# A change to a kernel

A Trainium2 kernel in raw Bass. Each change is traced through the code before it is run; then its result is given, and at the end why.

## The inputs

From the reference program:

~~~python
kernel_name = 'mk_flamingo_gated_d2_seqx_r4_af06a6'
~~~

The reference program's inputs, by name, type and shape:

~~~text
x: float32 [2, 1024, 256]
ctx_2048: float32 [2, 77, 512]
mask_BxS2_if0: int32 [2, 77]
g_xattn: float32 [2]
g_ffn: float32 [2]
L0_xattn_W_in: float32 [256, 256]
L0_xattn_b_in: float32 [256]
L0_xattn_g_res: float32 [256]
L0_xattn_g_init: float32 [512]
L0_ffn_Wr: float32 [256, 8]
L0_ffn_br: float32 [8]
L0_ffn_W1: float32 [8, 256, 1024]
L0_ffn_b1: float32 [8, 1024]
L0_ffn_W2: float32 [8, 1024, 256]
L0_ffn_b2: float32 [8, 256]
L1_xattn_w_qkv: float32 [768, 256]
L1_xattn_w_proj: float32 [256, 256]
L1_xattn_b_proj: float32 [256]
L1_ffn_gate_w: float32 [32, 256]
L1_ffn_w1: float32 [32, 256, 192]
L1_ffn_w3: float32 [32, 256, 192]
L1_ffn_w2: float32 [32, 192, 256]
L1_ffn_e_bias: float32 [32]
~~~

## The kernel

This version passes the check below. Parts that the changes do not touch are left out, as marked.

~~~python
from contextlib import ExitStack, contextmanager
import numpy as np
import concourse.bass as bass
from concourse import mybir
F32 = mybir.dt.float32
BF16 = mybir.dt.bfloat16
F16 = mybir.dt.float16
U32 = mybir.dt.uint32
I32 = mybir.dt.int32
ALU = mybir.AluOpType
ACT = mybir.ActivationFunctionType
AX = mybir.AxisListType
P = 128
B, S, D = 2, 1024, 256
DK = D // P
NTOK = B * S
NTILE = NTOK // P
TPB = S // P
CL, CD = 77, 512
# ... lines 20 to 29 left out
NGRP = B * HEADS // GH
# ... lines 31 to 34 left out
XCH = 4
CNTB, DEPB = 4, 3
QROWS = len(QB) * HD
AROWS = QROWS + 3
LN_EPS = 1e-5
RMS_EPS = 1e-5
# ... lines 41 to 80 left out
def moments(ch, nc, stats, n, mean, var, ve, tmp, eps):
    v = nc.vector
    v.tensor_tensor(tmp[0], stats[:, :, 1], stats[:, :, 4], ALU.add)
    v.tensor_tensor(tmp[1], stats[:, :, 1], stats[:, :, 4], ALU.subtract)
    ch(v.tensor_tensor(tmp[2], stats[:, :, 2], stats[:, :, 5], ALU.add))
    v.tensor_scalar(mean, tmp[0], 0.5, None, ALU.mult)
    ch(v.tensor_tensor(tmp[3], tmp[1], tmp[1], ALU.mult))
    ch(v.tensor_scalar(tmp[2], tmp[2], 1.0 / n, None, ALU.mult))
    ch(v.scalar_tensor_tensor(var, tmp[3], 0.25, tmp[2], ALU.mult, ALU.add))
    ch(v.tensor_scalar(ve, var, eps, None, ALU.add))
def make_env(nc, ctx, a, out):
    e = Memory()
    e.nc, e.a, e.out = nc, a, out
    def sb(name, shape, dt=F32):
        return ctx.enter_context(nc.sbuf_tensor(name, shape, dt))
# ... lines 96 to 100 left out
    e.w0_in, e.w13_early, e.w13_in, e.w2_in = (ctx.enter_context(nc.semaphore(n)) for n in ("w0_in", "w13_early", "w13_in", "w2_in"))
# ... lines 102 to 110 left out
    e.stats = sb("stats", [P, NTILE, 6])
    e.mean = sb("mean", [P, NTILE])
    e.rstd = sb("rstd", [P, NTILE])
    e.shift = sb("shift", [P, NTILE])
    e.var = sb("var", [P, NTILE])
    e.ve = sb("ve", [P, NTILE])
    e.std = sb("std", [P, NTILE])
    e.tmp = sb("ln_tmp", [P, 4, NTILE])
# ... lines 119 to 131 left out
    e.ps = ctx.enter_context(nc.psum_tensor("ps", [P, 8, HB], F32))
# ... lines 133 to 135 left out
    e.y = [dram("y0", [NTOK * K0 + P, D]), dram("y1", [NT1 * P, D])]
    e.qp = dram("q_parts", [3, D, NTOK], BF16)
    e.kp = dram("k_parts", [3, D, B, KEYS], BF16)
    def carve(off, shape, dt=F32, base=e.arena):
        n = int(np.prod(shape))
        words = n * (2 if dt in (BF16, F16) else 4) // 4
        v = base[:].rearrange("p a b -> p (a b)") if len(base.shape) == 3 else base[:]
        v = v[:, off // 4: off // 4 + words]
        if dt != F32:
            v = v.bitcast(dt)
        if len(shape) == 2:
            v = v.rearrange("p (a b) -> p a b", b=shape[1])
        if len(shape) == 3:
            v = v.rearrange("p (a b c) -> p a b c", b=shape[1], c=shape[2])
        if len(shape) == 4:
            v = v.rearrange("p (a b c d) -> p a b c d", b=shape[1], c=shape[2], d=shape[3])
        return v
    e.carve = carve
    e.w1 = carve(W1_0, [2, DK, H0])
    e.w2 = carve(W2_0, [E0, HK0, D])
    e.w13 = carve(0, [E1, DK, 2 * I1])
    e.w2b = carve(W2_1, [E1, 2, D])
    e.raw = Memory()
    e.raw.wqkv = carve(RAW0, [6, D])
    e.raw.wproj = carve(RAW0 + 6 * D * 4, [DK, D])
    e.raw.gate = carve(RAW0 + (6 + DK) * D * 4, [D])
    e.raw.b1 = carve(RAW0 + (7 + DK) * D * 4, [P])
    o = e.b2_at = ARENA0_END
    e.b2bc = carve(o, [E0, D]); o += E0 * D * 4
    e.wqkv_at = o
    e.wqkvT = carve(o, [DK, 3 * D]); o += DK * 3 * D * 4
    e.ctx = carve(o, [B, CD])[0:CL]; o += B * CD * 4
    e.b1T = carve(o, [E0 * HK0]); o += E0 * HK0 * 4
    e.wr = carve(o, [DK, E0]); o += DK * E0 * 4
    e.br = carve(o, [E0]); o += E0 * 4
    e.free0 = o
    e.dep = carve(o, [B, D]); o += B * D * 4
    e.plug = carve(o, [NTOK], BF16); o += NTOK * 2
    e.winT = carve(o, [DK, D]); o += DK * D * 4
    e.free1 = o
    o = TOP
    e.wprojT = carve(o, [DK, D]); o += DK * D * 4
    e.bproj = carve(o, [D]); o += D * 4
    e.gateT = carve(o, [DK, E1])
    return e
def prepare(e):
    nc, a, ps = e.nc, e.a, e.ps
    sem = e.sem
    ctx_in, win_in, gates_in = sem("ctx_in"), sem("win_in"), sem("gates_in")
    e.small_in = sem("small_in")
    x_in = [sem(f"x_in{c}") for c in range(XCH)]
    patch_consts, ident_set, decay_set = sem("patch_consts"), sem("ident_set"), sem("decay_set")
    tr_raw, tr_done = sem("prep_tr_raw"), sem("prep_tr_done")
    pool_step, dve_step = sem("prep_pool_step"), sem("prep_dve_step")
    var_ready, std_ready = sem("prep_var"), sem("prep_std")
    u_ready, lens_ready, bidx_raw = sem("u_ready"), sem("lens_ready"), sem("bidx_raw")
    begun_ready = sem("begun_ready")
    room = [[e.arena, e.free1, TOP], [e.scr, 0, NTILE * D * 4], [e.small, 0, P * 4]]
    def buf(shape, dt=F32):
        size = int(np.prod(shape)) * (2 if dt == BF16 else 4)
        for part in room:
            if part[1] + size <= part[2]:
                part[1] += size
                return e.carve(part[1] - size, shape, dt, base=part[0])
        raise ValueError("no room for " + str(shape))
    u = buf([B, D])[0:CL]
    win = buf([DK, D])
    ginit = buf([D])[0:CL]; gres = buf([DK]); g4 = buf([4])
    tri = buf([CL])[0:CL]
    earlier = buf([CL])[0:CL]
    ones = buf([CL])[0:CL]
    tdec = buf([CL])[0:CL]
    lens_i = buf([B]).bitcast(I32)[0:CL]; lens = buf([B])[0:CL]; lens_bc = buf([B, CL])[0:CL]
    BC = B * CL
    bidx = buf([BC + B])[0:CL]
    copies = buf([B])[0:CL]; inside = buf([B])[0:CL]; counts = buf([B])[0:CL]
    counts_bc = buf([B, CL], BF16)[0:CL]
    cs = buf([B, 6])[0:CL]; cm = buf([8, B])[0:CL]
    begun = e.ysb[:].rearrange("p a b -> p (a b)").bitcast(BF16).rearrange("p (b t) -> p b t", b=B)[0:CL]
    iota_t = e.xg[:].rearrange("p a b -> p (a b)")[0:CL, 0:S]
    NTR, BIB, TRB = 3, CNTB, 0
    N_CTX, N_WIN = 3, 3
    wrap = ps[0:CL, BIB + 1, 0:BC + B]
    same = ps[0:CL, TRB, 0:BC].rearrange("p (b q) -> p b q", b=B)
    turn = []
    for dk in range(DK):
        for et in range(DK):
            turn.append((win[:, et, dk * P:(dk + 1) * P], P, e.winT[:, dk, et * P:(et + 1) * P], gres[:, dk:dk + 1]))
    dt = float(-np.log(-np.expm1(np.float32(-PATCH_EPS)).astype(np.float32)).astype(np.float32))
    bcoef = float(np.exp(np.float32(-PATCH_EPS)))
    decay = [bcoef * float(np.exp(-dt * k)) for k in range(CL)]
    decay = [w for w in decay if np.float32(w) > 0]
    with nc.Block() as block:
        @block.sync
# ... lines 230 to 244 stand in the diff
                (e.bin[0:CL, :], a["L0_xattn_b_in"].partition_broadcast(CL)),
            ):
                load(dst, src, win_in)
        @block.gpsimd
        def _(pool):
            ch = Chain(pool, pool_step)
            g = nc.gpsimd
            g.memset(ones, 1.0)
            g.memset(tri, 1.0)
            ch(g.memset(earlier, 1.0))
            g.affine_select(out=tri, in_=tri, compare_op=ALU.is_ge, fill=0.0, base=0, pattern=[[1, CL]], channel_multiplier=-1)
            g.affine_select(out=earlier, in_=earlier, compare_op=ALU.is_gt, fill=0.0, base=0, pattern=[[-1, CL]], channel_multiplier=1)
            g.iota(iota_t, pattern=[[1, S]], base=0, channel_multiplier=0, allow_small_or_imprecise_dtypes=True)
            g.drain().then_inc(patch_consts, 1)
            g.memset(e.ident[:], 0.0)
            ch(g.memset(tdec, 0.0))
            g.affine_select(out=e.ident[:], in_=e.ident[:], compare_op=ALU.not_equal, fill=1.0, base=0, pattern=[[-1, P]], channel_multiplier=1).then_inc(ident_set, 1)
            for k, w in enumerate(decay):
                ch(g.affine_select(out=tdec, in_=tdec, compare_op=ALU.not_equal, fill=w, base=-k, pattern=[[1, CL]], channel_multiplier=-1))
            pool.sem_inc(decay_set, 1)
            g.memset(e.identb[:], 0.0)
            g.memset(e.not_earlier[:], 0.0)
            g.memset(e.token_u[:], 0)
            ch(g.memset(e.onesb[:], 1.0))
            g.affine_select(out=e.identb[:], in_=e.identb[:], compare_op=ALU.not_equal, fill=1.0, base=0, pattern=[[-1, P]], channel_multiplier=1)
            g.affine_select(out=e.not_earlier[:], in_=e.not_earlier[:], compare_op=ALU.is_gt, fill=-1.0, base=0, pattern=[[1, P]], channel_multiplier=-1)
            g.iota(e.iota[:], pattern=[[1, P]], base=0, channel_multiplier=0, allow_small_or_imprecise_dtypes=True)
            g.iota(e.iota_p[:], pattern=[[0, 1]], base=0, channel_multiplier=1, allow_small_or_imprecise_dtypes=True)
        @block.tensor
        def _(pe):
            def turns(first, end):
                for n in range(first, end):
                    src, rows = turn[n][0:2]
                    if n >= NTR:
                        pe.wait_ge(tr_done, n - NTR + 1)
                    nc.tensor.transpose(ps[:, TRB + n % NTR, 0:rows], src, e.ident[0:rows, 0:rows]).then_inc(tr_raw, 1)
            pe.wait_ge(lens_ready, B)
# ... lines 282 to 290 stand in the diff
            for b in range(B):
# ... lines 292 to 297 stand in the diff
                for n in range(first, end):
                    rows, dst, scale = turn[n][1:]
                    act.wait_ge(tr_raw, n + 1)
                    if scale is None:
                        nc.scalar.activation(dst, ps[:, TRB + n % NTR, 0:rows], ACT.Copy).then_inc(tr_done, 1)
                    else:
# ... lines 304 to 335 stand in the diff
            ch(v.tensor_reduce(copies, same, AX.X, ALU.add))
            ch(v.scalar_tensor_tensor(counts, copies, 0.0, inside, ALU.is_equal, ALU.mult))
# ... lines 338 to 367 stand in the diff
        (e.wr, a["L0_ffn_Wr"].rearrange("(k p) e -> p k e", p=P)),
        (e.br, a["L0_ffn_br"].partition_broadcast(P)),
        (raw.wqkv, a["L1_xattn_w_qkv"].rearrange("(k p) d -> p k d", p=P)),
        (raw.wproj, a["L1_xattn_w_proj"].rearrange("(k p) d -> p k d", p=P)),
        (raw.gate[0:E1, :], a["L1_ffn_gate_w"]),
        (raw.b1[0:E0 * HK0, :], a["L0_ffn_b1"].rearrange("e (k p) -> (e k) p", p=P)),
        (e.ebias[:], a["L1_ffn_e_bias"].partition_broadcast(P)),
        (e.bproj, a["L1_xattn_b_proj"].partition_broadcast(P)),
    ):
        eng.dma_start(dst, src, allow_slow_non_contiguous=True).then_inc(e.small_in, 16)
N_SMALL = 8
W2_EARLY = 5
def load_w2_first(e, eng, ex):
    eng.dma_start(e.w2[:, ex], e.a["L0_ffn_W2"][ex].rearrange("(k p) d -> p k d", p=P)).then_inc(e.w0_in, 16)
def load_b2(e, eng):
    eng.dma_start(e.b2bc, e.a["L0_ffn_b2"].rearrange("e d -> (e d)").partition_broadcast(P).rearrange("p (e d) -> p e d", d=D)).then_inc(e.w0_in, 16)
def later_turns(e):
    turn, raw = [], e.raw
    for dk in range(DK):
        for et in range(6):
            turn.append((raw.wqkv[:, et, dk * P:(dk + 1) * P], P, e.wqkvT[:, dk, et * P:(et + 1) * P]))
        for et in range(DK):
            turn.append((raw.wproj[:, et, dk * P:(dk + 1) * P], P, e.wprojT[:, dk, et * P:(et + 1) * P]))
        turn.append((raw.gate[0:E1, dk * P:(dk + 1) * P], E1, e.gateT[:, dk, :]))
    turn.append((raw.b1[0:E0 * HK0, :], E0 * HK0, e.b1T))
    return turn
def depool_mixer(e):
    nc, ps, sem = e.nc, e.ps, e.sem
    xn_ready, xT_raw, xT_ready = sem("mix_xn_ready"), sem("mix_xT_raw"), sem("mix_xT_ready")
    mixed_raw, x_new = sem("mix_raw"), sem("mix_x_new")
    oh_ready, step, dep_taken = sem("mix_oh_ready"), sem("mix_step"), sem("mix_dep_taken")
    U = 4
    LAG = 3
    xn = e.carve(0, [U, D], base=e.scr)
    xT = e.carve(U * D * 4, [U, DK, P], base=e.scr)
    oh = e.carve(2 * U * D * 4, [U, P], base=e.scr)
    with nc.Block() as block:
        @block.sync
        def _(sp):
            load_small(e, sp)
            for ex in range(W2_EARLY):
                load_w2_first(e, sp, ex)
        @block.vector
        def _(dve):
            v = nc.vector
            ch = Chain(dve, step)
            v.tensor_tensor(e.dep[0:CL], ps[0:CL, DEPB, :].rearrange("p (b d) -> p b d", b=B), e.bin[0:CL].unsqueeze(1).broadcast_to([CL, B, D]), ALU.add).then_inc(dep_taken, 1)
            for b in range(B):
                ch(v.tensor_scalar(e.plug[0:CL, b * S:(b + 1) * S], ps[0:CL, CNTB + 2 * b:CNTB + 2 * b + 2, :].rearrange("p a b -> p (a b)"), -1.0, 0.0, ALU.add, ALU.max))
            def patch(i):
                v.tensor_scalar(oh[0:CL, i % U, :], e.plug[0:CL, i * P:(i + 1) * P], e.iota_p[0:CL, :], None, ALU.is_equal).then_inc(oh_ready, 1)
            for i in range(U):
                patch(i)
            for i in range(NTILE + 1):
                if i < NTILE:
                    dve.wait_ge(mixed_raw, i + 1)
                    v.scalar_tensor_tensor(e.x[:, i, :], ps[:, U + i % U, 0:D], e.tg[:, 0:1], e.x[:, i, :], ALU.mult, ALU.add).then_inc(x_new, 1)
                if i + U < NTILE:
                    patch(i + U)
                if i >= 1:
                    dve.wait_ge(x_new, i)
                    v.bn_stats(e.stats[:, i - 1, :], e.x[:, i - 1, :])
        @block.tensor
        def _(pe):
            for i in range(NTILE + LAG):
                if i < NTILE:
                    pe.wait_ge(xn_ready, i + 1)
                    if i == DEPB:
                        pe.wait_ge(dep_taken, 1)
                    if i >= U:
                        pe.wait_ge(xT_ready, i - U + 1)
                    for k in range(DK):
                        last = nc.tensor.transpose(ps[:, i % U, k * P:(k + 1) * P], xn[:, i % U, k * P:(k + 1) * P], e.ident[:])
                    last.then_inc(xT_raw, 1)
                if i >= LAG:
                    j = i - LAG
                    pe.wait_ge(xT_ready, j + 1)
                    pe.wait_ge(oh_ready, j + 1)
                    if j >= U:
                        pe.wait_ge(x_new, j - U + 1)
# ... lines 448 to 451 left out
        def _(act):
            for i in range(NTILE + 2):
                if i < NTILE:
                    if i >= U:
                        act.wait_ge(xT_raw, i - U + 1)
                    nc.scalar.activation(xn[:, i % U, :], e.x[:, i, :], ACT.Identity, scale=e.rstd[:, i:i + 1], bias=e.shift[:, i:i + 1]).then_inc(xn_ready, 1)
# ... lines 458 to 463 left out
def router(e, layer):
    nc, ps, sem = e.nc, e.ps, e.sem
# ... lines 466 to 470 left out
    var_ready, std_ready, rstd_ready = (sem(nm + n) for n in ("var", "std", "rstd"))
# ... lines 472 to 476 left out
    with nc.Block() as block:
        @block.vector
        def _(dve):
            v = nc.vector
            ch = Chain(dve, step)
            moments(ch, nc, e.stats, D, e.mean[:], e.var[:], e.ve[:], [e.tmp[:, n, :] for n in range(4)], LN_EPS)
            v.engine_nop().then_inc(var_ready, 1)
            dve.wait_ge(std_ready, 1)
            ch(v.reciprocal(e.rstd[:], e.std[:]))
            v.scalar_tensor_tensor(e.shift[:], e.mean[:], -1.0, e.rstd[:], ALU.mult, ALU.mult).then_inc(rstd_ready, 1)
            if layer == 0:
                dve.wait_ge(e.small_in, 16 * N_SMALL)
            for i in range(NTILE):
                dve.wait_ge(lg_raw, i + 1)
                if layer == 0:
                    v.tensor_tensor(e.logits[:, i, :], ps[:, U + i % U, 0:ne], e.br, ALU.add).then_inc(lg_done, 1)
# ... lines 493 to 495 left out
        def _(act):
            def norm(i):
# ... lines 498 to 500 left out
                nc.scalar.activation(xn[:, i % R, :], e.x[:, i, :], ACT.Identity, scale=e.rstd[:, i:i + 1], bias=e.shift[:, i:i + 1]).then_inc(xn_ready, 1)
            act.wait_ge(var_ready, 1)
            nc.scalar.activation(e.std[:], e.ve[:], ACT.Sqrt).then_inc(std_ready, 1)
# ... lines 504 to 539 left out
def route(e, layer):
    nc, ps, sem = e.nc, e.ps, e.sem
# ... lines 542 to 548 left out
    TRB, NTR = 4, 3
# ... lines 550 to 571 left out
    tiles_i = buf([ne]).bitcast(I32); tiles = buf([ne]); upto = buf([ne]); start = buf([ne]); below = buf([ne])
# ... lines 573 to 591 left out
    with nc.Block() as block:
# ... lines 593 to 610 left out
        def _(act):
            for n, (src, rows, dst) in enumerate(turn):
                act.wait_ge(tr_raw, n + 1)
                nc.scalar.activation(dst, ps[:, TRB + n % NTR, 0:rows], ACT.Copy).then_inc(tr_done, 1)
# ... lines 615 to 636 left out
        def _(dve):
            v = nc.vector
            ch = Chain(dve, step)
            if layer == 1:
                v.engine_nop().then_inc(act_in, 1)
                dve.wait_ge(act_out, 1)
                ch(v.tensor_scalar(sig, sig, 1.0, None, ALU.add))
                ch(v.reciprocal(sig, sig))
                ch(v.tensor_tensor(sel, sig, e.ebias[:].unsqueeze(1).broadcast_to([P, NTILE, ne]), ALU.add))
# ... lines 646 to 651 left out
            if layer == 0:
                ch(v.tensor_tensor(w, top[:, :, 0:kk], bc(top[:, :, 0], kk), ALU.subtract))
                v.engine_nop().then_inc(act_in, 1)
# ... lines 655 to 658 left out
            for k in range(1, kk - 1):
                ch(v.tensor_tensor(maskb, maskb if k > 1 else chosen[:, 0], chosen[:, k], ALU.add))
            v.tensor_tensor(maskb, maskb if kk > 2 else chosen[:, 0], chosen[:, kk - 1], ALU.add).then_inc(mask_ready, 1)
            if layer == 0:
                dve.wait_ge(act_out, 1)
                ch(v.tensor_reduce(tot, w, AX.X, ALU.add))
                ch(v.reciprocal(tot, tot))
                ch(v.scalar_tensor_tensor(e.gate[:, :, 0:kk], w, e.tg[:, 2:3], bc(tot, kk), ALU.mult, ALU.mult))
# ... lines 667 to 670 left out
            ch(v.tensor_tensor_scan(flat(upto_i), flat(carry), flat(place), 0.0, ALU.mult, ALU.add))
            ch(v.tensor_scalar(tiles_i, upto_i[:, :, NTILE - 1], float(P - 1), None, ALU.add))
            ch(v.tensor_scalar(tiles_i, tiles_i, 7, None, ALU.logical_shift_right))
            v.memset(below, 1.0)
            ch(v.tensor_copy(tiles, tiles_i))
            ch(v.tensor_tensor_scan(upto, below, tiles, 0.0, ALU.mult, ALU.add))
            ch(v.tensor_tensor(start, upto, tiles, ALU.subtract))
            ch(v.tensor_tensor(place, ps[:, 0, 0:N].rearrange("p (i e) -> p i e", e=ne), upto_i.rearrange("p e i -> p i e"), ALU.add))
            ch(v.scalar_tensor_tensor(place, start.unsqueeze(1).broadcast_to([P, NTILE, ne]), float(P), place, ALU.mult, ALU.add))
            for k in range(kk):
                ch(v.tensor_tensor(work, chosen[:, k], place, ALU.mult))
                ch(v.tensor_reduce(slot[:, :, k], work, AX.X, ALU.add))
# ... lines 683 to 687 left out
            ch(v.tensor_scalar(minus_part, part_i, -1.0, None, ALU.mult))
            v.engine_nop().then_inc(parts_ready, 1)
# ... lines 690 to 693 left out
            for t in range(TURNS):
# ... lines 695 to 698 left out
                for u in range(WA[t % 2], W):
                    v.tensor_scalar(row_is[t % 2][:, u, :], e.iota[:], pf[:, q + u:q + u + 1], rf[:, q + u:q + u + 1], ALU.is_equal, ALU.mult).then_inc(col_ready, 1)
            ch(v.tensor_scalar(below, upto, e.iota_p[:], None, ALU.is_le))
            ch(v.tensor_reduce(first, below, AX.X, ALU.add))
# ... lines 703 to 705 left out
            if layer == 0:
                v.tensor_scalar(none, row, 0.0, spare, ALU.is_equal, ALU.mult)
            ch(v.tensor_scalar(row_i, row, -1.0, None, ALU.add))
            if layer == 0:
                v.scalar_tensor_tensor(e.row_u[:], none, -1.0, row, ALU.add, ALU.add)
# ... lines 711 to 714 left out
        def _(pe):
            for n, (src, rows, dst) in enumerate(turn):
                if n >= NTR:
                    pe.wait_ge(tr_done, n - NTR + 1)
                nc.tensor.transpose(ps[:, TRB + n % NTR, 0:rows], src, e.ident[0:rows, 0:rows]).then_inc(tr_raw, 1)
# ... lines 720 to 774 left out
def experts0(e):
    nc, ps, sem = e.nc, e.ps, e.sem
# ... lines 777 to 791 left out
    with nc.Block() as block:
# ... lines 793 to 856 left out
        def _(dve):
            v = nc.vector
            def out(j, r, turn, fresh):
# ... lines 860 to 864 left out
                v.tensor_tensor(e.ysb[:, r, :], ps[:, YB + r % 2, 0:D], e.b2bc[:, ex, :], ALU.add).then_inc(y_ready, 1)
# ... lines 866 to 869 left out
            def body(j, r, turn, first, last):
# ... lines 871 to 874 left out
                for k in range(HALF, HK0):
                    v.tensor_scalar(hT[:, r % 2, k, :], chunk(r, k), e.b1T[:, bass.ds(ex * HK0 + k, 1)], 0.0, ALU.add, ALU.max).then_inc(high_ready, 1)
# ... lines 877 to 885 left out
def experts1(e):
    nc, ps, sem = e.nc, e.ps, e.sem
# ... lines 888 to 903 left out
    with nc.Block() as block:
# ... lines 905 to 974 left out
        def _(dve):
# ... lines 976 to 985 left out
            def body(j, r, turn, first, last):
# ... lines 987 to 989 left out
                v.tensor_tensor(act_in[:, r % 2], ps[:, GB + r % 2, I1:2 * I1], silu[:, r % 2], ALU.mult).then_inc(a_ready, 1)
# ... lines 991 to 1008 left out
def combine(e, layer):
# ... lines 1010 to 1019 left out
    with nc.Block() as block:
        if layer == 0:
            @block.sync
            def _(sp):
                y = e.y[0][0:NTOK * kk, :].rearrange("(k i p) d -> p i k d", k=kk, p=P)
                def load(t):
                    for u in range(U):
                        i = t * U + u
                        if not isinstance(t, int):
                            sp.wait_ge(added, i - (U - 1))
                        sp.dma_start(yg[:, u, :, :], y[:, i, :, :]).then_inc(got[u], 16)
                load(0)
                with sp.Fori(1, TURNS) as t:
                    load(t)
# ... lines 1034 to 1044 left out
        def _(dve):
            v = nc.vector
            if last_layer:
# ... lines 1048 to 1052 left out
                for k in range(kk):
                    ins = v.tensor_tensor(scores[:, k].rearrange("p (i e) -> p i e", e=E1), e.chosen[:, k], e.sig, ALU.mult)
                ch(ins)
                for k in range(kk):
                    ins = v.tensor_reduce(w[:, :, k], scores[:, k].rearrange("p (i e) -> p i e", e=E1), AX.X, ALU.add)
                ch(ins)
                ch(v.tensor_reduce(tot, w, AX.X, ALU.add))
                ch(v.reciprocal(tot, tot))
                ch(v.scalar_tensor_tensor(e.gate[:], w, e.tg[:, 3:4], tot.unsqueeze(2).broadcast_to([P, NTILE, kk]), ALU.mult, ALU.mult))
            with dve.Fori(0, TURNS) as t:
                for pair in range(0, U, 2):
                    for k in range(kk):
                        for u in (pair, pair + 1):
# ... lines 1066 to 1070 left out
                            v.scalar_tensor_tensor(e.x[:, i, :], yg[:, u, k, :], e.gate[:, i, k:k + 1], e.x[:, i, :],
                                                   ALU.mult, ALU.add).then_inc(step if k < kk - 1 else added, 1)
                    if not last_layer:
                        for u in (pair, pair + 1):
                            i = t * U + u
                            dve.wait_ge(added, i + 1)
                            v.bn_stats(e.stats[:, i, :], e.x[:, i, :])
# ... lines 1078 to 1085 left out
def attention_buffers(e):
# ... lines 1087 to 1098 left out
    v_at = ATT0 + B * MT * D * 4
    e.v_all = place(ATT0, v_at)([B, MT, D])
# ... lines 1101 to 1115 left out
def project_qkv(e):
    nc, ps, sem, a = e.nc, e.ps, e.sem, e.a
    step, var_ready, std_ready, shift_ready = (sem("qkv_" + n) for n in ("step", "var", "std", "shift"))
# ... lines 1119 to 1130 left out
    with nc.Block() as block:
# ... lines 1132 to 1149 left out
        def _(pe):
            for n in range(4):
                nc.tensor.transpose(ps[:, UB + n, 0:CL], e.ctx[:, n // DK, (n % DK) * P:(n % DK + 1) * P], e.ident[0:CL, 0:CL]).then_inc(unit_raw, 1)
# ... lines 1153 to 1181 left out
        def _(act):
            act.wait_ge(var_ready, 1)
            nc.scalar.activation(e.std[:], e.ve[:], ACT.Sqrt).then_inc(std_ready, 1)
            def norm(c):
                for u in range(U):
# ... lines 1187 to 1189 left out
                    nc.scalar.activation(e.xn_a[:, u, :], e.x[:, i, :], ACT.Identity, scale=e.rstd[:, i:i + 1], bias=e.shift[:, i:i + 1]).then_inc(xn_ready, 1)
# ... lines 1191 to 1221 left out
        def _(dve):
            v = nc.vector
            ch = Chain(dve, step)
            moments(ch, nc, e.stats, D, e.mean[:], e.var[:], e.ve[:], [e.tmp[:, n, :] for n in range(4)], LN_EPS)
            v.engine_nop().then_inc(var_ready, 1)
            dve.wait_ge(std_ready, 1)
            ch(v.reciprocal(e.rstd[:], e.std[:]))
            v.scalar_tensor_tensor(e.shift[:], e.mean[:], -1.0, e.rstd[:], ALU.mult, ALU.mult).then_inc(shift_ready, 1)
            for b in range(B):
                v.tensor_copy(e.v_all[0:CL, b, 0, :], e.ctx[:, b, D:2 * D])
            def left(c, w):
                for n in range(4):
# ... lines 1234 to 1236 left out
                    v.scalar_tensor_tensor(e.left[:, n, 0:w], ps[:, UB + n, 0:w], SCALE[n // DK] if c >= 0 else 1.0, e.parts[c % 2][:, n, 0, 0:w],
                                           ALU.mult, ALU.subtract).then_inc(left1, 1)
# ... lines 1239 to 1263 left out
def batch_of(g):
    return g // (NGRP // B), g % (NGRP // B)
def load_group(e, sp, g, u):
# ... lines 1267 to 1269 left out
    for n, (cq, ck) in enumerate(zip(QB, KB)):
        rows = slice(n * HD, (n + 1) * HD)
# ... lines 1272 to 1291 left out
def attend(e):
    nc, ps, sem = e.nc, e.ps, e.sem
# ... lines 1294 to 1332 left out
    def odds_at(s, first, last):
        for which in split_at(s - 1, first, last):
            yield "turn", which, 0
        for pos, which, n in maxima_at(s, first, last):
            if n % (2 * GH) == 2 * GH - 1:
                yield "ctx", which, n // (2 * GH)
# ... lines 1339 to 1354 left out
    with nc.Block() as block:
# ... lines 1356 to 1375 left out
        def _(pool):
# ... lines 1377 to 1389 left out
            def negate(g, c):
                pool.wait_ge(rows_max, g * 2 + (1 + c))
                pool.sem_inc(carrier, 1)
                ch(g_.tensor_scalar(e.rest, e.row_max, -1.0, None, ALU.mult))
                ch(g_.tensor_scalar(e.neg[:, 0], e.rest, 1.0, None, ALU.mult))
                ch(g_.tensor_tensor(e.rest, e.rest, e.neg[:, 0], ALU.subtract))
                ch(g_.tensor_scalar(e.neg[:, 1], e.rest, 1.0, None, ALU.mult))
                g_.tensor_tensor(e.neg[:, 2], e.rest, e.neg[:, 1], ALU.subtract).then_inc(neg_ready, 1)
            def normalise(b, gg, c, count):
                pool.wait_ge(half_inverted, count)
                pool.sem_inc(carrier, 1)
                for t in range(HT):
                    ins = g_.tensor_tensor(e.att[:, b * TPB + (c * HT + t), bass.ds(gg * (GH * HD), GH * HD)].rearrange("p (h r) -> p h r", h=GH),
                                           e.sums[:, t, :, 0:HD], e.rec[:, t, :].unsqueeze(2).broadcast_to([P, GH, HD]), ALU.mult)
# ... lines 1404 to 1432 left out
        def _(pe):
# ... lines 1434 to 1492 left out
            def body(g, u, first, last):
# ... lines 1494 to 1496 left out
                for s in range(STEPS):
# ... lines 1498 to 1526 left out
                    for what, which, n in odds_at(s, first, last):
                        if what == "ctx":
# ... lines 1529 to 1574 left out
        def _(dve):
# ... lines 1576 to 1592 left out
            def invert(count, use):
# ... lines 1594 to 1596 left out
                v.reciprocal(e.rec, e.sums[:, :, :, HD]).then_inc(half_inverted, 1)
            def turned(g, c):
# ... lines 1599 to 1602 left out
                v.engine_nop().then_inc(misc_done, 1)
            def body(g, u, first, last):
                odds.at(misc_before(g))
                before = maxima_before(g)
                for s in range(STEPS):
# ... lines 1608 to 1622 left out
                    for what, which, n in order:
# ... lines 1624 to 1626 left out
                        if what == "ctx":
# ... lines 1628 to 1644 left out
def project_out(e):
    nc, ps, sem, a = e.nc, e.ps, e.sem, e.a
# ... lines 1647 to 1650 left out
    with nc.Block() as block:
# ... lines 1652 to 1682 left out
        def _(dve):
            v = nc.vector
            for i in range(NTILE + 2):
                if i < NTILE:
                    dve.wait_ge(o_raw, i + 1)
                    v.tensor_tensor(sums[:, i, :], ps[:, U + i % U, 0:D], e.bproj, ALU.add).then_inc(biased, 1)
                if 0 < i <= NTILE:
                    dve.wait_ge(biased, i)
                    v.scalar_tensor_tensor(e.x[:, i - 1, :], sums[:, i - 1, :], e.tg[:, 1:2], e.x[:, i - 1, :], ALU.mult, ALU.add).then_inc(x_new, 1)
                if i >= 2:
                    dve.wait_ge(x_new, i - 1)
                    v.bn_stats(e.stats[:, i - 2, :], e.x[:, i - 2, :])
def flamingo_block(nc, out, **inputs):
    with ExitStack() as ctx:
        e = make_env(nc, ctx, inputs, out)
# ... lines 1698 to 1708 left out
def kernel(**inputs):
# ... lines 1710 to 1714 left out
    out = nc.dram_tensor("out", (B, S, D), F32, kind="ExternalOutput").ap()
    flamingo_block(nc, out, **aps)
    return run_bass_kernel_spmd(nc, [arrays], core_ids=[0]).results[0]["out"]
~~~

## The check

Each version is built for the chip and then run in the instruction-level simulator with its race detector on. The run must end, and the outputs must be finite and agree with the reference within bounds. A version can fail by a data race, a semaphore race, a deadlock, NaN or inf, wrong values, a read of memory that it has not written, or a refusal by the build. The simulator fills memory that was never written with NaN and refuses most reads of bytes that still belong to an earlier tile.

## Change 1, to the kernel above

~~~diff
--- before.py
+++ after.py
@@ -230,15 +230,15 @@
         def _(sp):
             def load(dst, src, loaded):
                 sp.dma_start(dst, src, allow_slow_non_contiguous=True).then_inc(loaded, 16)
+            x = a["x"].rearrange("b (t p) d -> p (b t) d", p=P)
+            for c in range(XCH):
+                tiles = slice(c * NTILE // XCH, (c + 1) * NTILE // XCH)
+                load(e.x[:, tiles], x[:, tiles], x_in[c])
             load(lens_i, a["mask_BxS2_if0"].rearrange("b s -> s b"), ctx_in)
             load(e.ctx, a["ctx_2048"].rearrange("b s d -> s b d"), ctx_in)
             load(ginit, a["L0_xattn_g_init"][0:D].partition_broadcast(CL), ctx_in)
             load(g4[:, 0:2], a["g_xattn"].partition_broadcast(P), gates_in)
             load(g4[:, 2:4], a["g_ffn"].partition_broadcast(P), gates_in)
-            x = a["x"].rearrange("b (t p) d -> p (b t) d", p=P)
-            for c in range(XCH):
-                tiles = slice(c * NTILE // XCH, (c + 1) * NTILE // XCH)
-                load(e.x[:, tiles], x[:, tiles], x_in[c])
             for dst, src in (
                 (win, a["L0_xattn_W_in"].rearrange("(k p) d -> p k d", p=P)),
                 (gres, a["L0_xattn_g_res"].rearrange("(k p) -> p k", p=P)),
@@ -282,9 +282,6 @@
             for b in range(B):
                 nc.tensor.matmul(ps[0:CL, BIB, b * CL:(b + 1) * CL], lens_bc[:, b, :], tri, start=True, stop=True)
             nc.tensor.matmul(ps[0:CL, BIB, BC:BC + B], tri, lens, start=True, stop=True).then_inc(bidx_raw, 1)
-            pe.wait_ge(decay_set, 1)
-            pe.wait_ge(u_ready, B)
-            nc.tensor.matmul(ps[0:CL, DEPB, :], tdec, u.rearrange("p b d -> p (b d)"), start=True, stop=True)
             pe.wait_ge(ident_set, 1)
             pe.wait_ge(win_in, 16 * N_WIN)
             turns(0, len(turn))
@@ -292,6 +289,9 @@
                 pe.wait_ge(begun_ready, b + 1)
                 for h in range(S // HB):
                     nc.tensor.matmul(ps[0:CL, CNTB + 2 * b + h, :], counts_bc[:, b, :], begun[:, b, h * HB:(h + 1) * HB], start=True, stop=True)
+            pe.wait_ge(decay_set, 1)
+            pe.wait_ge(u_ready, B)
+            nc.tensor.matmul(ps[0:CL, DEPB, :], tdec, u.rearrange("p b d -> p (b d)"), start=True, stop=True)
         @block.scalar
         def _(act):
             def copies(first, end):
@@ -304,32 +304,37 @@
                         nc.scalar.activation(dst, ps[:, TRB + n % NTR, 0:rows], ACT.Copy, scale=scale).then_inc(tr_done, 1)
             act.wait_ge(gates_in, 32)
             nc.scalar.activation(e.tg[:], g4, ACT.Tanh)
-            act.wait_ge(var_ready, 1)
-            nc.scalar.activation(cm[:, 6, :], cm[:, 5, :], ACT.Sqrt).then_inc(std_ready, 1)
             act.wait_ge(win_in, 16 * N_WIN)
             copies(0, len(turn))
             for n in range(2):
-                act.wait_ge(var_ready, 2 + n)
+                act.wait_ge(var_ready, 1 + n)
                 nc.scalar.activation(e.std[:], e.ve[:], ACT.Sqrt).then_inc(std_ready, 1)
+            act.wait_ge(var_ready, 3)
+            nc.scalar.activation(cm[:, 6, :], cm[:, 5, :], ACT.Sqrt).then_inc(std_ready, 1)
         @block.vector
         def _(dve):
             ch = Chain(dve, dve_step)
             v = nc.vector
+            for i in range(NTILE):
+                if i % (NTILE // XCH) == 0:
+                    dve.wait_ge(x_in[i // (NTILE // XCH)], 16)
+                v.bn_stats(e.stats[:, i, :], e.x[:, i, :])
             dve.wait_ge(ctx_in, 16 * N_CTX)
             ch(v.tensor_copy(lens, lens_i))
             dve.wait_ge(patch_consts, 1)
             for b in range(B):
                 v.tensor_scalar(lens_bc[:, b, :], ones, lens[:, b:b + 1], None, ALU.mult).then_inc(lens_ready, 1)
+            t = [e.tmp[:, n, :] for n in range(4)]
+            moments(ch, nc, e.stats, D, e.mean[:], e.var[:], e.ve[:], t, LN_EPS)
+            v.engine_nop().then_inc(var_ready, 1)
             for b in range(B):
-                ch(v.bn_stats(cs[:, b, :], e.ctx[:, b, :]))
-            c = [cm[:, n, :] for n in range(8)]
-            moments(ch, nc, cs, CD, c[4], c[5], c[6], c[0:4], RMS_EPS)
-            ch(v.tensor_tensor(c[0], c[4], c[4], ALU.mult))
-            v.tensor_tensor(c[5], c[0], c[6], ALU.add).then_inc(var_ready, 1)
+                v.bn_stats(cs[:, b, :], e.ctx[:, b, :])
             dve.wait_ge(bidx_raw, 1)
             ch(v.tensor_scalar(bidx, ps[0:CL, BIB, 0:BC + B], -1.0, None, ALU.add))
             ch(v.tensor_scalar(wrap, bidx, 0.0, float(S), ALU.is_lt, ALU.mult))
             ch(v.tensor_tensor(bidx, bidx, wrap, ALU.add))
+            def begin(b):
+                v.tensor_scalar(begun[:, b, :], iota_t, bidx[:, BC + b:BC + b + 1], None, ALU.is_ge).then_inc(begun_ready, 1)
             for b in range(B):
                 v.scalar_tensor_tensor(same[:, b, :], bidx[:, b * CL:(b + 1) * CL], bidx[:, BC + b:BC + b + 1], earlier, ALU.is_equal, ALU.mult)
             ch(v.tensor_scalar(inside, bidx[:, BC:BC + B], 0.0, None, ALU.is_ge))
@@ -338,30 +343,24 @@
             for b in range(B):
                 v.tensor_scalar(counts_bc[:, b, :], ones, counts[:, b:b + 1], None, ALU.mult)
             dve.wait_ge(std_ready, 1)
-            ch(v.reciprocal(c[7], c[6]))
-            for b in range(B):
-                v.scalar_tensor_tensor(u[:, b, :], e.ctx[:, b, 0:D], cm[:, 7, b:b + 1], ginit, ALU.mult, ALU.mult).then_inc(u_ready, 1)
-            def begin(b):
-                v.tensor_scalar(begun[:, b, :], iota_t, bidx[:, BC + b:BC + b + 1], None, ALU.is_ge).then_inc(begun_ready, 1)
-            for i in range(NTILE):
-                if i % (NTILE // XCH) == 0:
-                    dve.wait_ge(x_in[i // (NTILE // XCH)], 16)
-                v.bn_stats(e.stats[:, i, :], e.x[:, i, :])
-            ch(v.memset(e.tmp[:, 0, :], 0.0))
-            t = [e.tmp[:, n, :] for n in range(4)]
-            moments(ch, nc, e.stats, D, e.mean[:], e.var[:], e.ve[:], t, LN_EPS)
-            v.engine_nop().then_inc(var_ready, 1)
-            begin(0)
-            dve.wait_ge(std_ready, 2)
             ch(v.reciprocal(e.rstd[:], e.std[:]))
             ch(v.tensor_tensor(e.tmp[:, 0, :], e.rstd[:], e.rstd[:], ALU.mult))
             ch(v.tensor_tensor(e.tmp[:, 1, :], e.tmp[:, 0, :], e.var[:], ALU.mult))
             v.tensor_scalar(e.ve[:], e.tmp[:, 1, :], RMS_EPS, None, ALU.add).then_inc(var_ready, 1)
+            begin(0)
+            c = [cm[:, n, :] for n in range(8)]
+            moments(ch, nc, cs, CD, c[4], c[5], c[6], c[0:4], RMS_EPS)
+            ch(v.tensor_tensor(c[0], c[4], c[4], ALU.mult))
+            v.tensor_tensor(c[5], c[0], c[6], ALU.add).then_inc(var_ready, 1)
             begin(1)
-            dve.wait_ge(std_ready, 3)
+            dve.wait_ge(std_ready, 2)
             ch(v.reciprocal(e.tmp[:, 2, :], e.std[:]))
             ch(v.tensor_tensor(e.rstd[:], e.rstd[:], e.tmp[:, 2, :], ALU.mult))
-            ch(v.scalar_tensor_tensor(e.shift[:], e.mean[:], -1.0, e.rstd[:], ALU.mult, ALU.mult))
+            v.scalar_tensor_tensor(e.shift[:], e.mean[:], -1.0, e.rstd[:], ALU.mult, ALU.mult)
+            dve.wait_ge(std_ready, 3)
+            ch(v.reciprocal(c[7], c[6]))
+            for b in range(B):
+                v.scalar_tensor_tensor(u[:, b, :], e.ctx[:, b, 0:D], cm[:, 7, b:b + 1], ginit, ALU.mult, ALU.mult).then_inc(u_ready, 1)
 def load_small(e, eng):
     a, raw = e.a, e.raw
     for dst, src in (
~~~

### Trace

1. Hunks in order.
 - Sync queue: the `x` chunk loads (`x_in[c]`) move ahead of the `ctx_in` and `gates_in` loads.
 - Tensor, first part: `wait_ge(decay_set, 1)`, `wait_ge(u_ready, B)` and the `DEPB` matmul leave their place before `turns`.
 - Tensor, second part: those three lines reappear after the count matmuls.
 - Scalar: the `cm` Sqrt moves from first to last; the `e.std` waits become `1 + n`, then 3.
 - Vector: `bn_stats` over `e.x` and its `moments` come first; the `cs` moments and `u` go last; `begin` is defined earlier; the `memset` of `e.tmp[:, 0, :]` goes; the last `shift` loses its `ch`.

2. Sync queue. Each chunk has its own `x_in[c]` with one increment of 16. `ctx_in` receives three loads and is waited at 16*3; `gates_in` receives two and is waited at 32. Every wait is for the full total, so the issue order does not matter.

3. Semaphore counts between Scalar and Vector. Vector raises `var_ready` to 1 after the LN moments, Scalar waits 1 and raises `std_ready` to 1; Vector waits 1, writes `e.ve`, raises 2; Scalar raises `std_ready` to 2. The `cs` moments raise `var_ready` to 3, Scalar writes `cm[:, 6]`, `std_ready` becomes 3, and Vector then takes `c[7]`. Scalar reaches these only after `copies(0, 4)`, which needs `tr_raw` from Tensor. Tensor's transposes need `lens_ready`, `ident_set` and `win_in`; `lens_ready` is raised before any `std_ready` wait. No cycle here.

4. Tensor's later waits. `begun_ready` 1 follows Vector's `std_ready` 1, and 2 follows the `cs` moments; neither needs `u_ready`. `u_ready` reaches B=2 at the end of Vector's stream, and Tensor waits for it last. No deadlock.

5. The removed `memset` and operand freshness. `moments` writes `tmp[0]` to `tmp[3]` before reading them, so no value of the memset is used. Between the last `bn_stats` on `e.x` and `moments` stand chained `tensor_copy` and the two `lens_bc` writes. Likewise `cs` is followed by several chained instructions. `e.std` is rewritten by Scalar only after `var_ready` 2, after the chained reciprocal that read it. `c[6]` is read by the add that itself raises `var_ready` to 3, before Scalar overwrites it.

6. The moved waits also have to be examined for what else they ordered. PSUM banks: `TRB = 0`, `NTR = 3`, so `turns` writes banks 0, 1, 2 and then, at n=3, bank 0 again. `DEPB` is bank 3, `BIB` is bank 4, `wrap` is bank 5. But `same = ps[0:CL, TRB, 0:BC]` is also bank 0, columns 0 to 153, partitions 0 to 76.

7. Who orders Vector's use of `same` against the transposes into bank 0? Vector writes `same[:, b, :]` after `dve.wait_ge(bidx_raw, 1)` and reads it in `ch(v.tensor_reduce(copies, same, AX.X, ALU.add))`. Before the change Tensor held at `pe.wait_ge(u_ready, B)` ahead of `turns`, and `u` was written after that chained reduce, so the transposes came later. After the change, the lines between the `bidx_raw` increment and the first transpose are only `pe.wait_ge(ident_set, 1)` and `pe.wait_ge(win_in, 16 * N_WIN)`. The first is raised by Pool, the second by DMAs. For n=0 to 2 `turns` waits on nothing else; for n=3 it waits `tr_done` 1, raised by Scalar after `tr_raw` 1.

8. Could Vector be ordered the other way? Its waits before `same` are `x_in`, `ctx_in`, `patch_consts` and `bidx_raw`; none follows a transpose, and `std_ready` is waited only after the reduce. So transpose n=0 into `ps[:, 0, 0:128]` (and n=3), and Scalar's `ACT.Copy` from that bank, are unordered with Vector's write and read of the same bytes. The Trainium skill says of PSUM that two engines in one bank and quadrant at once raise a collision, with no arbitration.

9. The remaining banks. The count matmuls for b=0 write banks 4 and 5 after `begun_ready` 1, which follows the chained reads of `BIB` and `wrap`. Bank 3 is used by the `DEPB` matmul alone. These stay ordered.

10. Forecast: the moved `u_ready` wait was the only order between `same` and the transposes in bank 0. The race detector should report Tensor (or Scalar) against Vector there; any corrupted `winT` or counts would be secondary to that report.

Verdict before the run: it fails with a data race (chance of passing: 4 in 100).

### Result

The version failed with a data race.

~~~text
PsumBankConflict: PSUM bank conflict (core 0): DVE WRITE(ps) and the earlier PE WRITE(ps) both use PSUM bank 0, partitions 0-31, and nothing orders them: the earlier instruction is PE instruction #7 and engine DVE is only synchronized with PE instructions through #3.
Prior Instruction I-170 :  PE Matmult wait:S[prep_tr_done]>=1 out=[dt.float32@ps_set:[[4096, 128], [1, 128]]] in=[dt.float32@ident_set:[[128, 128], [1, 128]], dt.float32@scratch_set+384:[[4096, 128], [1, 128]]] start_tensor_calc=True stop_tensor_calc=True is_transpose=True tile_size=(128, 128) tile_position=(0, 0)  update:S[prep_tr_raw]++1
Current Instruction I-250 : DVE TensorScalarPtr wait:S[prep_dve_step]>=9 out=[dt.float32@ps_set:[[4096, 77], [1, 77]]] in=[dt.float32@scratch_set+1153:[[4096, 77], [1, 77]], dt.float32@scratch_set+1307:[[4096, 77], [1, 1]], dt.float32@scratch_set+768:[[4096, 77], [1, 77]]] op0=AluOpType.is_equal reverse0=False op1=AluOpType.mult reverse1=False apply_transpose=False is_tensor_scalar_addr=False is_scalar_tensor_tensor=True is_tensor_tensor_scan=False negate_second_output=False 
~~~

## Trying a fix

Steps 6 to 8 found it: the bank 0 conflict pairs I-170, the n=3 transpose (`prep_tr_done` >= 1), with I-250, Vector's write of `same`, ordered only after PE #3. The scratch needs a bank that no transpose uses; `BIB + 2`, bank 6, serves.

~~~diff
--- before.py
+++ after.py
@@ -217,5 +217,5 @@
     N_CTX, N_WIN = 3, 3
     wrap = ps[0:CL, BIB + 1, 0:BC + B]
-    same = ps[0:CL, TRB, 0:BC].rearrange("p (b q) -> p b q", b=B)
+    same = ps[0:CL, BIB + 2, 0:BC].rearrange("p (b q) -> p b q", b=B)
     turn = []
     for dk in range(DK):
~~~

Transposes keep banks 0 to 2. Bank 6 is next written by the count matmul for b=1, which waits for `begun_ready` 2; that increment follows the chained reduce of `same`. The 154 columns fit one bank, and no count or SBUF space changes. The remaining risk is a fault hidden behind this first report, perhaps in reordered Vector results or in a left-out helper, but the printed chains appear to order them. Chance of passing: 90 in 100.

The patched version passed the check.

The patched version passed, so the simulator finds no unordered use of the bank now holding `same`; it was not run on a chip. The patch cures the fault: the transposes no longer share a bank with `same`, and the chained reduce precedes `begun_ready` 2, which gates the next writer of bank 6. It adds no wait and gives up no part of the change. The definition of `Chain` is among the left-out lines, so the order through `ch` is not shown in full; the message does print I-250 with a wait on `prep_dve_step`, which is the semaphore given to that chain.

## Why change 1 failed

The message and the Trainium skill's PSUM page give the deciding rule: two engines must not use one bank and quadrant unordered. Before the change `pe.wait_ge(u_ready, B)` protected the bank, because `u` was written after the chained reduce of `same`.

A chip would be at risk: an overlap in time raises `PSUM_COLLISION`, and even without one `same` can overwrite a transpose that Scalar has not yet copied to `winT` (not run).

The trace in hindsight. Steps 6 to 8 decided it, and they hold: bank 0 is shared, the `u_ready` wait was its only guard, and no Vector wait before `same` follows a transpose. The message names one of the two transposes that step 8 listed. Step 9's statement about bank 3 holds within `prepare`, the block it examined. The patched version keeps the new order and moves only `same`, so its pass settles, for the simulator, the questions of deadlock, semaphore counts and the dropped memset in steps 3 to 5.

To carry over. When a wait is moved later on an engine's queue, list every PSUM bank and quadrant that the instructions now ahead of it read or write, and check whether another engine still uses that bank and quadrant, under another name too, with only that wait as its order.
